# A change to a kernel

A Trainium2 kernel in raw Bass. Each change is traced through the code before it is run; then its result is given, and at the end why.

## The inputs

From the reference program:

~~~python
kernel_name = 'mk_xattn_seq_d4_seqx_r8_f4bdc3'
~~~

The reference program's inputs, by name, type and shape:

~~~text
x: float32 [64, 64, 256]
ctx_1024: float32 [64, 64, 128]
pos_1xS: int32 [1, 64]
mask_BxS2_bk0: bool [64, 64]
mask_BxS_ik0: int32 [64, 64]
L0_xattn_W_mem: float32 [256, 128]
L0_xattn_W_gate: float32 [256, 512]
L0_xattn_b_gate: float32 [256]
L0_xattn_norm_w: float32 [256]
L1_xattn_ln_q_g: float32 [256]
L1_xattn_ln_q_b: float32 [256]
L1_xattn_Wq: float32 [256, 1024]
L1_xattn_Wkv: float32 [128, 2048]
L1_xattn_Wo: float32 [1024, 256]
L1_xattn_attn_gate: float32 [1]
L1_xattn_ln_ff_g: float32 [256]
L1_xattn_ln_ff_b: float32 [256]
L1_xattn_W1: float32 [256, 1024]
L1_xattn_W2: float32 [1024, 256]
L1_xattn_ff_gate: float32 [1]
L2_xattn_ln_in_w: float32 [256]
L2_xattn_ln_post_attn_w: float32 [256]
L2_xattn_ln_post_cross_w: float32 [256]
L2_xattn_v_qkv: float32 [256, 768]
L2_xattn_l_qkv: float32 [256, 768]
L2_xattn_v_dense: float32 [256, 256]
L2_xattn_l_dense: float32 [256, 256]
L2_xattn_cq_w: float32 [256, 128]
L2_xattn_ckv_w: float32 [128, 256]
L2_xattn_cdense_w: float32 [128, 256]
L2_xattn_v_gate: float32 [256, 688]
L2_xattn_v_up: float32 [256, 688]
L2_xattn_v_down: float32 [688, 256]
L2_xattn_l_gate: float32 [256, 688]
L2_xattn_l_up: float32 [256, 688]
L2_xattn_l_down: float32 [688, 256]
L3_xattn_ln_in_w: float32 [256]
L3_xattn_ln_post_attn_w: float32 [256]
L3_xattn_ln_post_cross_w: float32 [256]
L3_xattn_v_qkv: float32 [256, 768]
L3_xattn_l_qkv: float32 [256, 768]
L3_xattn_v_dense: float32 [256, 256]
L3_xattn_l_dense: float32 [256, 256]
L3_xattn_cq_w: float32 [256, 128]
L3_xattn_ckv_w: float32 [128, 256]
L3_xattn_cdense_w: float32 [128, 256]
L3_xattn_v_gate: float32 [256, 688]
L3_xattn_v_up: float32 [256, 688]
L3_xattn_v_down: float32 [688, 256]
L3_xattn_l_gate: float32 [256, 688]
L3_xattn_l_up: float32 [256, 688]
L3_xattn_l_down: float32 [688, 256]
~~~

## The kernel

This version passes the check below. Parts that the changes do not touch are left out, as marked.

~~~python
from contextlib import ExitStack
import numpy as np
import concourse.bass as bass
from concourse import mybir
ALU = mybir.AluOpType
ACT = mybir.ActivationFunctionType
F32 = mybir.dt.float32
BF16 = mybir.dt.bfloat16
I32 = mybir.dt.int32
U8 = mybir.dt.uint8
AX_X = mybir.AxisListType.X
P = 128
B, S, D, E = 64, 64, 256, 128
# ... lines 14 to 17 left out
T = G * S
PAIRS = G // 2
DT = D // P
H = 16
L1_HD, L1_INNER, L1_FF = 64, 1024, 1024
JT = L1_INNER // P
NF = L1_FF // P
HD, CHD = D // H, E // H
# ... lines 26 to 31 stand in the diff
RSQRT_UNIT = 1.5 ** (1 / 7)
RSQRT_SEED = float(0x5F3759DF - (1 << 30) - 3843802)
SLOTS = 4
UNITS = 4
PTS = 4
BANKS = 8
# ... lines 38 to 43 left out
def norm_steps(n, at, h=0, gap=3.0):
    steps = [(at, "squares", n, h), (at + gap, "sums", n, h), (at + 2 * gap, "spread", n, h)]
    if n in (1, 2):
        steps = [(at, "mean", n)] + [(when + 2.0, *step) for when, *step in steps]
    return steps
# ... lines 49 to 55 stand in the diff
    steps = []
    for j in range(JT):
        at, e, key = 17.4 * (j // 2), j % 2, ("l1", 1, j)
        steps += [(at + 2.6 * e, "l1k", j), (at + 2.6 * e + 0.9, "l1q", j), (at + 5.5 + 4.0 * e, "l1v", j),
                  (at + 5.4 + 0.01 * e, "scores", key), (at + 8.0 + 3.5 * e, "prob", key), (at + 13.5 + 7.0 * e, "trans", key),
# ... lines 61 to 63 left out
    end = 8.7 * JT
# ... lines 65 to 67 left out
        for k, (when, step) in enumerate(((0.5, ("trans", ("l1", 1, j))), (2.0, ("pv", ("l1", 1, j))), (5.0, ("wo", j)))):
# ... lines 69 to 78 left out
    at = 9.0
# ... lines 80 to 88 left out
        at = c * i + 1.5
# ... lines 90 to 94 left out
        at = c * (3 + 4 * h + 2.5) + 1.5 + 2.8
        steps += [(at, "dense", n, h), *norm_steps(3 * n - 2, at + 1.2, h, 2.0)[:2], (at + 2.4, "cq", n, h)]
    at = 8 * c + 1.5
# ... lines 98 to 129 left out
def first_use(token):
    return token[1:3] == (0, 0)
def attention_lane(n):
    return q_stage(n)[0] + [(when + q_stage(n)[1], *step) for when, *step in attention_stage(n)[0]]
def global_order():
# ... lines 135 to 138 left out
    (l0, _), (l1, end), (f1, _), (finish, _) = l0_stage(), l1_stage(), f1_stage(), out_stage()
    then((0, 0, l0, (0, 0), (46, 46)), (1, 0, l0, (0, 8), (46, 54)))
    at = next(n for n, (_, token) in enumerate(order) if token == ("memN", 0, 0, 1))
    order.insert(at + 1, (order[at][0], ("table", 0, 0)))
    whole = ((0, 0), (110, 110))
    for turn in range(TURNS):
# ... lines 145 to 149 left out
        then((0, turn, attention_lane(2), *whole), (1, turn, l1, (0, 3), (end - 11, 80), (end, 92)), (1, turn, f1, (0, 92.5), (32, 125)))
# ... lines 151 to 153 left out
        then((1, turn, ffn_stage(3)[0], (0, 0), (45, 45)), (0, turn, finish, (0, 2), (3, 4)), (0, turn + 1, l0, (0, 5), (46, 46)))
    then((1, TURNS - 1, finish, (0, 0), (3, 3)))
    return [(when, token) for when, token in order if token[0] != "weigh" or first_use(token)]
LATE_AT = {3: 0, 5: 1, 6: 3, 8: 4}
# ... lines 158 to 164 stand in the diff
    n = where[0] if where else None
    def chain(*costs):
        return [(engine, cost, k - 1 if k else None) for k, (engine, cost) in enumerate(costs)]
    if step == "scores":
        if kind == "l0":
            return chain(("PE", 1.8), ("DVE", 0.4), ("ACT", 1.2))
        softmax = (("DVE", 1.3), ("ACT", 0.55)) if by_vector(where[0]) else (("DVE", 0.65 if kind != "cross" else 0.85), ("ACT", 2.35))
        return chain(("PE", 0.02 if where[0][2] % 2 else {"l1": 2.0, "self": 1.35, "cross": 1.05}[kind]), *softmax)
# ... lines 173 to 182 left out
    if step == "spread":
        own = chain(("PE", 0.3 if n in HALVED else 0.45), ("DVE", {0: 1.5, 1: 2.45, 2: 2.45, 4: 0.95, 7: 0.95, 5: 1.15, 8: 1.15}.get(n, 1.75)))
        return own + [("POOL", 1.5 if n in HALVED else 2.15, 1)] if n in LATE_AT else own
    if step == "table":
        return [("DVE", 3.3, None), ("PE", 0.4, 0), ("ACT", 0.3, None), ("POOL", 0.1, 0)]
    if step == "rot":
        return [("DVE", 1.45, None), ("POOL", 2.4, None)]
    if step == "keys":
        return [("POOL", 2.15, None)]
    if step == "weigh":
# ... lines 193 to 203 stand in the diff
        "l1h": (("PE", 1.75), ("ACT", 0.55)), "w2": (("PE", 1.75),), "qk": (("PE", 2.2), ("ACT", 0.55)), "rope": (("DVE", 0.9),),
        "v": (("PE", 3.45), ("ACT", 1.5)), "cv": (("PE", 1.05), ("ACT", 0.55)), "ck": (("PE", 0.9), ("ACT", 0.55)), "values": (("ACT", 0.8),),
        "ckeys": (("POOL", 2.15),), "dense": (("PE", 2.5), ("DVE", 0.65)), "cq": (("PE", 0.9), ("ACT", 0.4)), "cdense": (("PE", 1.0), ("DVE", 0.65)),
        "g": (("PE", 2.2), ("ACT", 1.1)), "silu": (("DVE", 0.9), ("POOL", 0.45)), "down": (("PE", 2.2),), "out": (("PE", 0.5), ("ACT", 0.55)),
        "store": (("SP", 3.0),), "load": (("SP", 5.0),)}[step])
BANK_FREE = {"g": 0.55, "sums": 0.25}
def follows(step, turn, where):
    n, last = (where[0], where[-1]) if where else (None, None)
    norm = 3 * n - 3 if step in ("qk", "v") else None
    def of(engine, *names):
        return [(engine, turn, *name) for name in names if not isinstance(name[-1], int) or name[-1] >= 0]
    if step == "load":
        return [] if turn == 0 else [("PE", turn - 1, "pv", ("self", 3, 7)), (None, turn - 1, "store")]
    if step == "masks":
        before = [(None, turn - 1, "store"), (None, turn - 1, "u", 3, FT - 1)] if turn else []
        return of(None, ("load",)) + before
    if step in ("x", "ctx"):
# ... lines 221 to 223 left out
    if step in ("mem", "memN"):
        return of(None, ("x", 0), ("x", 1), ("ctx",))
    if step in ("scores", "prob", "trans", "pv"):
        key = where[0]
# ... lines 228 to 234 left out
        if step in ("trans", "prob"):
# ... lines 236 to 256 left out
    if step == "weigh":
        return of("PE", ("g", n, last - 1)) if last else of("DVE", ("sums", 5 if n == 2 else 8, 0))
    if step == "g":
        return of(None, ("weigh", *where)) + of("DVE", ("spread", 5 if n == 2 else 8, 1)) + of(None, ("silu", n, last - 2)) + of("DVE", ("u", n, last - 2))
# ... lines 261 to 267 stand in the diff
            "l1v": of("PE", ("l0pv", 1)) + (of("PE", ("pv", ("l1", 1, last // 2 * 2 - 3))) if last is not None and last > 3 else []),
            "l1q": of(None, ("spread", 1, 0), ("l1k", last)), "wo": of(None, ("pv", ("l1", 1, (last or 0) | 1))), "res1": of(None, ("wo", JT - 1)),
            "zero_s": of("PE", ("wo", JT - 1)), "res2": of(None, ("w2", NF - 1)), "l1h": of(None, ("spread", 2, 0)) + of("PE", ("w2", (last or 0) - 3)),
            "w2": of(None, ("l1h", last)), "res3": of(None, ("down", n, FT - 1)), "rot": of(None, ("qk", *where), ("rope", n, (last or 0) - 2)),
# ... lines 272 to 274 left out
            "down": of("DVE", ("u", *where)), "out": of(None, ("res3", 3)) + of("POOL", ("u", 3, FT - 1)), "store": of(None, ("out", 1))}[step]
SHARED = ("scores", "prob", "trans")
# ... lines 277 to 285 left out
    return key[0] in TOGETHER and key[2] % 2 == 0
# ... lines 287 to 291 left out
    return step, None if step in SHARED else s, engine
def schedule(nominal):
    place = {token: when - (0.0 if token[0] in BULK else LEAD) for when, token in nominal}
    heads = {}
    for _, token in nominal:
# ... lines 297 to 302 left out
    begin, end, over, ready_at = {}, {}, {}, {}
# ... lines 304 to 308 left out
    def leave(token):
        if token is None:
            return 0.0
        step = token[0]
        if step == "sum":
            return over.get(({"wo": "res1", "w2": "res2", "down": "res3"}[token[2][0]], *token[2][1:]))
        if step == "table":
# ... lines 316 to 321 stand in the diff
            if (token, engine) in begin:
                early = step in BANK_FREE and not (step == "g" and token[4] == FT - 1)
                return begin[token, engine] + BANK_FREE[step] if early else end[token, engine]
        return None
    def inputs(token):
        if token not in ready_at:
            step, s, turn, *where = token
            latest = 0.0
            for engine, t, name, *at in follows(step, turn, where):
                if name == "weigh" and not first_use(token):
                    continue
                other = (name, s if name != "table" else 0, t, *at)
# ... lines 334 to 339 left out
    def slot():
        if len(chunks) < SLOTS:
            return 0.0
        when = end.get((chunks[len(chunks) - SLOTS][1], "PE"))
        return None if when is None else when + LOADED
    def room(token):
        step, s, turn, *where = token
        key = where[0] if where else None
        if step == "weigh":
            return slot()
        if begins_chunk(token):
# ... lines 351 to 357 stand in the diff
            both = 1 if key[0] in PAIRED else 0
            needed = range(max(0, len(units) - UNITS), max(0, len(units) - UNITS + 1 + both))
            if any(("trans", *units[u]) not in orders_set for u in needed):
                return None
            return banks(1 + both)
        if step == "trans":
            if transposed and begins_pair(transposed[-1][2]) and (s, turn, key) != (*transposed[-1][:2], product(transposed[-1][2])):
                return None
            if len(transposed) >= PTS and not used(transposed[-PTS]):
# ... lines 367 to 372 left out
        if step in ("wo", "w2", "down"):
            return 0.0 if accumulation(token) in uses else banks(2)
        return 0.0
    def free_banks():
        return sorted((when, b) for b, when in enumerate(map(leave, holds)) if when is not None)
    def banks(count):
        free = free_banks()
        return free[count - 1][0] if len(free) >= count else None
    def hold(token, b):
        bank_of[token], held_by[token] = b, holds[b]
        holds[b] = token
# ... lines 384 to 400 left out
    while True:
# ... lines 402 to 419 left out
        for (_, _, engine), queue in waiting.items():
# ... lines 421 to 426 left out
        start, _, engine, token, k, at, free = min((f for f in found if f[2] == first[2] and f[0] <= first[0] + SLACK), key=lambda f: f[1])
        step, s, turn, *where = token
        pieces = parts(step, where)
        if pieces[k][2] is None and token not in orders_set:
            orders_set.add(token)
            heads[step, s].pop()
            if step == "l1h" and where[0] % 2 == 0:
                chunks.append((("f1", s, turn, where[0] // 2), ("w2", s, turn, where[0] + 1)))
            elif step == "weigh" or begins_chunk(token):
                chunks.append((("ffn", s, turn, *where), ("down", s, turn, *where)))
            for j, (other, _, follow) in enumerate(pieces):
                if follow is None and j != k:
                    waiting.setdefault(key_of(step, s, other), []).append((token, j, at))
# ... lines 440 to 445 stand in the diff
                    hold(token, free_banks()[0][1])
                elif where[0][2] % 2 == 0:
                    (_, one), (_, other) = free_banks()[:2]
                    hold(token, one)
                    hold((step, s, turn, (*where[0][:2], where[0][2] + 1)), other)
                number[token] = len(units)
                units.append(token[1:])
            if step == "trans":
# ... lines 454 to 473 left out
        for j, (other, _, follow) in enumerate(pieces):
            if follow == k:
                waiting.setdefault(key_of(step, s, other), []).append((token, j, clock[engine]))
        if all((token, other) in end for other, _, _ in pieces):
            over[token] = max(end[token, other] for other, _, _ in pieces)
ORDER, PAUSES, BEGIN, END, BANK, HELD, CHUNK_USES = schedule(global_order())
# ... lines 480 to 486 left out
    for token in ORDER["POOL"]:
# ... lines 488 to 499 left out
TRANS_AT = [token[1:] for token in counted("trans")]
TRANS = numbered(TRANS_AT)
# ... lines 502 to 515 left out
        self.sem, self.per_turn = sem, per_turn
# ... lines 517 to 520 left out
def xattn_kernel(nc, a, out):
# ... lines 522 to 527 left out
    def sem(name):
        return ctx.enter_context(nc.semaphore(name))
    def pair(name, per_turn):
        return [Signal(sem(f"{name}_{x}"), per_turn) for x in "ab"]
# ... lines 532 to 559 left out
    PT = sb("PT", [P, PTS, T])
# ... lines 561 to 569 left out
        st = Stream()
        st.xT = sb(f"xT_{x}", [P, DT, T])
        st.ctxT = sb(f"ctxT_{x}", [P, T])
        st.xs = sb(f"xs_{x}", [P, 2, DT, T])
        st.xn, st.xv = st.xs[:, 0], st.xs[:, 1]
        st.masks = sb(f"masks_{x}", [P, 2, T], BF16)
        st.all, st.is_v = st.masks[:, 0, :], st.masks[:, 1, :]
        media = sb(f"media_{x}", [P, PAIRS * S // 2])
        st.media_bias = media[:, :].bitcast(BF16).rearrange("p (a s) -> p a s", s=S)
        raw = sb(f"media_raw_{x}", [2, PAIRS * S // 4])
        st.media_words = raw[:, :].bitcast(I32)
        st.media_raw = raw[:, :].bitcast(U8).rearrange("p (a s) -> p a s", s=S)
        norm = sb(f"norm_{x}", [P, 16])
        st.minus_half_var, st.rstd, st.step_a, st.step_b = (norm[:, k * PAIRS:(k + 1) * PAIRS] for k in range(4))
        st.arena = sb(f"arena_{x}", [P, 7168])
# ... lines 585 to 593 left out
        st.x_raw = part(A_VS, PAIRS, D)
        st.ctx_raw = part(A_VS + 1024, PAIRS, E)
        st.types_raw = st.arena[:, A_VS + 1536:A_VS + 2048].bitcast(I32)
        st.memT = part(A_QK, DT, T)
        st.memN = part(A_QK + 1024, 2, 2, D)
        st.l1_k = part(A_K, 4, T)
        st.l1_v = part(A_QK, 2, G, 2, S)
        st.l1_q = part(A_VS, 4, T)
        st.l1_att = st.xv
        st.l1_hid = part(A_K, 3, T)
        st.kbd = part(A_K, 2, 2, 8 * S)
        st.v_self = part(A_VS, G, 8, 32)
        st.v_cross = part(A_VC, 2, 2, 8, 32)
        st.qk = part(A_QK, 4, T)
        st.silu_g = part(A_K, 2, T)
        st.hid_l = part(A_K + 1024, 2, T)
        st.hid_v = part(A_QK, 2, T)
        st.g_copy = part(A_QK + 1024, 2, T)
        st.out_rows = part(A_K, PAIRS, D)
        streams.append(st)
    banks = [pb(f"bank{k}") for k in range(BANKS)]
# ... lines 615 to 619 left out
    chunk_loaded = [sem(f"chunk{k}_loaded") for k in range(SLOTS)]
# ... lines 621 to 629 left out
    l0_ctx_ready, gate_ready = pair("l0_ctx_ready", 2), pair("gate_ready", 2)
# ... lines 631 to 640 left out
    wo_done, hid_ready, w2_done = pair("wo_done", JT), pair("hid_ready", NF), pair("w2_done", NF)
    qk_ready, turned, cosined, sined, roped = (pair(name, 8) for name in ("qk_ready", "turned", "cosined", "sined", "roped"))
    v_ready, kbd_built = pair("v_ready", 4), pair("kbd_built", 32)
# ... lines 644 to 650 stand in the diff
        return banks[BANK[token]]
    def full(token):
# ... lines 653 to 655 left out
    def emptied(token):
# ... lines 657 to 670 left out
        last = where[-1] if where else 0
# ... lines 672 to 686 left out
        if step in ("cv", "ck"):
# ... lines 688 to 694 left out
        if step in ("g", "u"):
# ... lines 696 to 702 left out
    def pt_freed(unit):
        s, turn, key = unit
        if key[0] == "l0":
            return filled(("l0pv", s, turn, 1))
        return pv_done, PV[s, turn, product(key)] + 1
    def taken(use):
        s, turn, key = use
        if key[0] == "l1":
            return o_taken[s].at(turn, key[2] + 1)
        return o_taken[s].at(turn, JT + 12 * (key[1] - 2) + (8 if key[0] == "cross" else 0) + key[2] + 1)
# ... lines 713 to 727 stand in the diff
        return w_ring[:, n % SLOTS, :], (chunk_loaded[n % SLOTS], count)
    def f1_weights(ring):
# ... lines 730 to 766 left out
    with nc.Block() as block:
        @block.sync
        def _(q):
# ... lines 770 to 784 left out
            def resident(k, dst, src):
                q.dma_start(dst, src).then_inc(w_loaded[k], 16)
            def load_chunk(*key):
                ring, _ = chunk(*key)
# ... lines 789 to 797 left out
                here = chunk_loaded[n % SLOTS]
                if key[0] == "f1":
                    c = key[3]
                    w_1, w_2 = f1_weights(ring)
                    q.dma_start(w_1, tiles(a["L1_W1"])[:, :, 2 * c * P:2 * (c + 1) * P]).then_inc(here, 16)
                    q.dma_start(w_2, tiles(a["L1_W2"])[:, 2 * c:2 * c + 2, :]).then_inc(here, 16)
                    return
                layer, j = key[3:]
                rows = P if j < FT - 1 else FR
                into, down = ffn_weights(ring)
                if not first_use(key):
                    q.wait_ge(*kept_at(layer, j))
                    for dst, src in zip(rarer(rare_share(ring), j), rarer(scratch[FT * (layer - 2) + j], j)):
                        q.dma_start(dst, src).then_inc(here, 16)
# ... lines 812 to 818 stand in the diff
            load(1, 0)
            resident(1, w_kv[:, :], a["L1_Wkv"])
# ... lines 821 to 825 left out
            for token in ORDER["SP"][:SLOTS]:
# ... lines 827 to 836 left out
            for step, *where in ORDER["SP"][SLOTS:]:
# ... lines 838 to 841 left out
                elif step == "keep":
                    n, j = where[2:]
                    ring, _ = chunk("ffn", *where)
                    q.wait_ge(weighed, FT * (n - 2) + j + 1)
                    for dst, src in zip(rarer(scratch[FT * (n - 2) + j], j), rarer(rare_share(ring), j)):
                        q.dma_start(dst, src).then_inc(kept_at(n, j)[0], 16)
# ... lines 848 to 858 left out
        def _(pe):
# ... lines 860 to 865 left out
            def fill(token):
                if HELD[token] is not None:
                    pe.wait_ge(*emptied(HELD[token]))
                pause(token, bank(token))
                return bank(token)
# ... lines 871 to 884 left out
            def scores(s, turn, key):
# ... lines 886 to 889 left out
                if key[0] in PAIRED:
                    other = ("scores", s, turn, (*key[:2], key[2] + 1))
                    if HELD[other] is not None:
                        pe.wait_ge(*emptied(HELD[other]))
# ... lines 894 to 959 left out
            def values(s, turn, key):
# ... lines 961 to 966 left out
                if key[0] == "l1":
                    i = key[2]
                    other = ("pv", s, turn, (*key[:2], i - 1))
                    if HELD[other] is not None:
                        pe.wait_ge(*emptied(HELD[other]))
# ... lines 972 to 999 left out
            def accumulate(token, begins):
                if begins:
                    for m in range(DT):
                        if HELD["sum", m, accumulation(token)] is not None:
                            pe.wait_ge(*emptied(HELD["sum", m, accumulation(token)]))
                return sums(token)
            def stages(every):
                for token in ORDER["PE"]:
# ... lines 1008 to 1046 left out
                        scores(s, turn, *where)
                    if step == "trans":
                        transposes(s, turn, *where)
# ... lines 1050 to 1065 stand in the diff
                        b = fill(token)
                        for k in range(DT):
                            mm(b[:, :], w_gate[:, k, m * P:(m + 1) * P], st.xT[:, k, :], start=(k == 0), stop=False)
                        pe.wait_ge(*l0_ctx_ready[s].at(turn, 2))
                        for k in range(DT):
                            last = mm(b[:, :], w_gate[:, DT + k, m * P:(m + 1) * P], st.xv[:, k, :], start=False, stop=(k == DT - 1))
# ... lines 1072 to 1123 left out
                    if step == "wo":
                        j = where[0]
                        pe.wait_ge(*o_taken[s].at(turn, j + 1))
                        acc = accumulate(token, j == 0)
# ... lines 1128 to 1143 left out
                    if step == "w2":
                        j = where[0]
                        ring, _ = chunk("f1", s, turn, j // 2)
                        pe.wait_ge(*hid_ready[s].at(turn, j + 1))
                        acc = accumulate(token, j == 0)
# ... lines 1149 to 1152 left out
                    if step == "qk":
                        n, i = where
                        b = fill(token)
                        if turn == 0 and i == 0:
                            pe.wait_ge(w_weighed, n - 1)
# ... lines 1158 to 1191 left out
                    if step == "dense":
                        n, h = where
                        half = span(4, h)
# ... lines 1195 to 1202 left out
                    if step == "cq":
                        n, h = where
                        b = fill(token)
                        pe.wait_ge(*emptied(("dense", s, turn, n, h)))
# ... lines 1207 to 1217 left out
                    if step in ("g", "u"):
# ... lines 1219 to 1223 left out
                        if step == "g":
                            pe.wait_ge(*((weighed, FT * (n - 2) + j + 1) if first_use(token) else there))
# ... lines 1226 to 1231 left out
                        for k in range(DT):
                            for to, of in sides:
                                mm(to, of["l"][:, k, 0:rows], st.xn[:, k, :], start=(k == 0), stop=(not every and k == DT - 1))
                        for k in range(DT):
                            for to, of in sides:
                                if every:
                                    last = mm(to, of["v"][:, k, 0:rows], st.xv[:, k, :], start=False, stop=(k == DT - 1))
                                else:
                                    last = mm(by_batch(to)[:, :, LATE:S], of["v"][:, k, 0:rows], by_batch(st.xv[:, k, :])[:, :, LATE:S],
                                              start=False, stop=(k == DT - 1), skip_group_check=True)
# ... lines 1242 to 1260 stand in the diff
                                last = mm(by_batch(acc[m][:, :])[:, :, LATE:S], wv, by_batch(hv)[:, :, LATE:S],
                                          start=False, stop=(j == FT - 1), skip_group_check=True)
                        last.then_inc(down_done[s].sem, 1)
                    if step == "out":
                        i = where[0]
                        b = fill(token)
# ... lines 1267 to 1274 left out
            mm(first[1][:, 0:1], ones[0:S, :], PT[0:S, 0, 256:257], start=True, stop=True).then_inc(s_early, 1)
# ... lines 1276 to 1283 left out
        def _(act):
            A = nc.scalar.activation
            def constant(dst, src, done):
                act.dma_start(dst, src).then_inc(done, 16)
# ... lines 1288 to 1302 left out
            for token in ORDER["ACT"]:
                step, s, turn, *where = token
                st = streams[s]
                if step == "table":
                    act.wait_ge(s_const, 16 * CONSTS)
                    A(gate_scalars[:, :], gate_scalars[:, :], ACT.Tanh).then_inc(s_tanh, 1)
                if step == "x":
                    m = where[0]
                    act.wait_ge(*filled(token))
                    A(st.xT[:, m, :], bank(token)[:, :], ACT.Copy).then_inc(xT_loaded[s].sem, 1)
                if step == "ctx":
                    act.wait_ge(*filled(token))
                    A(st.ctxT[:, :], bank(token)[:, :], ACT.Copy).then_inc(xT_loaded[s].sem, 1)
                if step == "mem":
# ... lines 1317 to 1319 left out
                    A(st.memT[:, where[0], :], bank(token)[:, :], ACT.Identity, scale=D ** -0.5).then_inc(mem_ready[s].sem, 1)
                if step == "scores":
                    key = where[0]
                    u = UNIT[s, turn, key]
                    if by_vector(key):
                        v = Ebuf[:, u % UNITS, 0:width(key) * S]
                        act.wait_ge(lowered, LOWER[s, turn, key] + 1)
                        if key[0] == "cross":
                            act.wait_ge(*rstd_ready[s].at(turn, RUN[scale_of(key)] + 1))
                            A(v, v, ACT.Exp, scale=query_scale(st, key)).then_inc(exped, 1)
                        else:
                            A(v, v, ACT.Exp).then_inc(exped, 1)
# ... lines 1332 to 1336 left out
                    if u >= UNITS:
                        act.wait_ge(pt_full, TRANS[UNIT_AT[u - UNITS]] + 1)
# ... lines 1339 to 1343 left out
                if step == "trans":
                    key = where[0]
                    t = TRANS[s, turn, key]
                    act.wait_ge(pt_full, t + 1)
                    if t >= PTS:
                        act.wait_ge(*pt_freed(TRANS_AT[t - PTS]))
                    A(PT[:, t % PTS, 0:width(key) * S], bank(token)[:, 0:width(key) * S], ACT.Copy).then_inc(pt_ready, 1)
                if step == "l0pv":
# ... lines 1352 to 1359 stand in the diff
                    act.wait_ge(*mask_step[s].at(turn, 3))
                    act.wait_ge(*filled(token))
                    A(st.xn[:, m, :], bank(token)[:, :], ACT.Tanh, scale=0.5, bias=gain("L0_b_gate", m)).then_inc(gate_ready[s].sem, 1)
                if step == "squares":
# ... lines 1364 to 1367 left out
                    if n in HALVED:
                        act.wait_ge(*res_done[s].at(turn, RES_AT[n] + h + 1))
                        A(sq[:, :, 0:HALF], st.xT[:, :, span(n, h)], ACT.Square).then_inc(sq_ready, 2)
                    else:
                        for m in range(DT):
# ... lines 1373 to 1379 left out
                            A(sq[:, m, :], src[:, m, :], ACT.Square).then_inc(sq_ready, 1)
                if step == "l1k":
# ... lines 1382 to 1387 left out
                    A(st.l1_k[:, j % 4, :], bank(token)[:, :], ACT.Copy).then_inc(l1_k_ready[s].sem, 1)
                if step == "l1q":
                    j = where[0]
                    act.wait_ge(*filled(token))
                    A(st.l1_q[:, j % 4, :], bank(token)[:, :], ACT.Identity, scale=L1_HD ** -0.5).then_inc(l1_q_ready[s].sem, 1)
                if step == "l1h":
# ... lines 1394 to 1397 left out
                    A(st.l1_hid[:, j % 3, :], bank(token)[:, :], ACT.Gelu).then_inc(hid_ready[s].sem, 1)
                if step == "qk":
# ... lines 1400 to 1402 left out
                    A(st.qk[:, where[1], :], bank(token)[:, :], ACT.Copy).then_inc(qk_ready[s].sem, 1)
                if step == "v":
# ... lines 1405 to 1409 left out
                    for r in range(2):
                        for e in range(2):
                            src = b[64 * r:64 * r + 64, :].rearrange("p (c h e d) -> p c h e d", c=2, h=8, e=2)[:, :, :, e, :]
                            dst = st.v_self[64 * e:64 * e + 64, 4 * i + r:4 * i + r + 3:2, :, 16 * e:16 * e + 16]
                            last = A(dst, src, ACT.Copy)
                    last.then_inc(v_ready[s].sem, 1)
                if step == "cv":
# ... lines 1417 to 1419 left out
                    A(st.qk[:, 2, :], bank(token)[:, :], ACT.Copy).then_inc(cv_ready[s].sem, 1)
                if step == "ck":
# ... lines 1422 to 1424 left out
                    A(st.qk[:, 1, :], bank(token)[:, :], ACT.Copy).then_inc(ck_ready[s].sem, 1)
                if step == "cq":
# ... lines 1427 to 1429 left out
                    A(st.qk[:, 0, span(4, h)], bank(token)[:, 0:HALF], ACT.Identity, scale=CHD ** -0.5).then_inc(cq_ready[s].sem, 1)
                if step == "values":
# ... lines 1432 to 1436 left out
                    for e in range(2):
                        rows = slice(64 * e, 64 * e + 64)
                        src = st.qk[rows, 2, p * P:(p + 1) * P].rearrange("p (r h f d) -> p r h f d", r=2, h=4, f=2)
                        dst = st.v_cross[rows, p % 2, :, :, :].rearrange("p r (h f) c -> p r h f c", f=2)
                        for f in range(2):
                            last = A(dst[:, :, :, f, 16 * f + 8 * e:16 * f + 8 * e + 8], src[:, :, :, f, :], ACT.Copy)
# ... lines 1443 to 1456 stand in the diff
                        act.wait_ge(*sv_ready[s].at(turn, k - 1))
                    act.wait_ge(*g_ready[s].at(turn, k + 1))
                    A(st.silu_g[0:rows, j % 2, :], st.g_copy[0:rows, j % 2, :], ACT.Tanh, scale=0.5).then_inc(th_ready[s].sem, 1)
                if step == "out":
# ... lines 1461 to 1463 left out
                    A(st.out_rows[:, 2 * i:2 * i + 2, :], bank(token)[:, :].rearrange("p (q d) -> p q d", d=D), ACT.Copy
                      ).then_inc(out_ready[s].sem, 1)
        @block.vector
        def _(dve):
# ... lines 1468 to 1474 left out
            V.tensor_scalar(is_one, PT[0:S, 0, 0:S].bitcast(I32), 1.0, None, ALU.is_equal).then_inc(s_early, 1)
            dve.wait_ge(s_early, 2)
            V.tensor_tensor(PT[0:S, 0, 128:128 + LATE], is_one[:, 0:LATE], is_one[:, 1:LATE + 1], ALU.mult).then_inc(s_early, 1)
            dve.wait_ge(s_early, 3)
            V.reduce_sum(PT[0:S, 0, 256:257], PT[0:S, 0, 128:128 + LATE], AX_X).then_inc(s_early, 1)
            dve.wait_ge(s_early, 5)
            V.tensor_copy(early[:, 1:2].bitcast(I32), first[1][:, 0:1]).then_inc(s_early, 1)
            for token in ORDER["DVE"]:
# ... lines 1483 to 1536 left out
                if step == "scores":
# ... lines 1538 to 1542 left out
                    V.reduce_max(minus_max[:, u % UNITS, 0:g], cells(bank(token)[:, 0:g * S]), AX_X, negate=True).then_inc(maxed, 1)
                    if by_vector(key):
                        if u >= UNITS:
                            dve.wait_ge(pt_full, TRANS[UNIT_AT[u - UNITS]] + 1)
# ... lines 1547 to 1612 left out
                if step == "spread":
# ... lines 1614 to 1621 left out
                    dst, ready = {0: (st.xT, x0_ready), 1: (st.xn, normed),
# ... lines 1623 to 1631 left out
                    if n in LATE_AT:
                        dve.wait_ge(*xn_ready[s].at(turn, XN_AT[n] + 2 * h + 2))
                        V.tensor_tensor(late(st.xv[:, :, at]), late(st.xn[:, :, at]), late(both(st.is_v[:, at])), ALU.mult).then_inc(xv_late[s].sem, 1)
                if step == "l1v":
                    j, b = where[0], bank(token)
                    if j == 0:
                        dve.wait_ge(*filled(("l0pv", s, turn, 1)))
# ... lines 1639 to 1644 left out
                if step == "pv":
                    key = where[0]
                    if key[0] == "l1":
                        dve.wait_ge(pv_done, PV[s, turn, key] + 1)
                        for j in (key[2] - 1, key[2]):
                            if j >= 2:
                                dve.wait_ge(*wo_done[s].at(turn, j - 1))
                            V.tensor_copy(st.l1_att[:, j % 2, :], bank((step, s, turn, (*key[:2], j)))[:, :]).then_inc(o_taken[s].sem, 1)
# ... lines 1653 to 1659 left out
                    if key[0] == "cross":
                        p = key[2] // 2
                        dve.wait_ge(pv_done, PV[s, turn, key] + 1)
                        V.tensor_copy(st.xv[:, 0, p * P:(p + 1) * P], bank(token)[:, 0:P]).then_inc(o_taken[s].sem, 1)
# ... lines 1664 to 1687 left out
                if step in ("dense", "cdense"):
                    v = st.xT[:, :, span(4, where[1])]
                    dve.wait_ge(*filled(token))
# ... lines 1691 to 1704 stand in the diff
                        dve.wait_ge(*filled(token))
                        up = bank(token)[0:rows, :]
                    else:
                        dve.wait_ge(*g_ready[s].at(turn, k + 1))
                        up = st.g_copy[0:rows, 1 - j % 2, :]
# ... lines 1710 to 1715 left out
                    hv = by_batch(st.hid_v[0:rows, j % 2, :])[:, :, LATE:S]
                    V.scalar_tensor_tensor(out=hv, in0=hv, scalar=0.5, in1=by_batch(up)[:, :, LATE:S],
                                           op0=ALU.mult, op1=ALU.mult).then_inc(hv_late[s].sem, 1)
                if step == "res3":
                    n = where[0]
                    dve.wait_ge(*down_done[s].at(turn, FT * (n - 1)))
                    for m in range(DT):
                        V.tensor_tensor(st.xT[:, m, :], sums(("down", s, turn, n))[m][:, :], st.xT[:, m, :], ALU.add).then_inc(res_done[s].sem, 1)
        @block.gpsimd
        def _(pool):
            G_ = nc.gpsimd
            for s in range(STREAMS):
                G_.memset(streams[s].arena[:, A_VC:A_VC + 1024], 0.0)
            for token in ORDER["POOL"]:
# ... lines 1730 to 1734 left out
                if step == "prob":
# ... lines 1736 to 1739 left out
                    G_.tensor_tensor(v, v, row_rcp[:, n % 3, 0:g].unsqueeze(2).broadcast_to([P, g, S]), ALU.mult).then_inc(probs_ready, 1)
                if step == "zero_s":
                    pool.wait_ge(*wo_done[s].at(turn, JT))
                    G_.memset(st.arena[:, A_VS:A_VS + 2048], 0.0).then_inc(v_zeroed[s].sem, 1)
                    if turn == 0 and s == 0:
                        for n in (2, 3):
# ... lines 1746 to 1749 left out
                            for of in (w_qkv, w_dense):
                                rare, other = of[n, "v"][:, :, :], of[n, "l"][:, :, :]
                                last = G_.tensor_tensor(rare, rare, other, ALU.subtract)
                            last.then_inc(w_weighed, 1)
# ... lines 1754 to 1761 left out
                if step == "rot":
# ... lines 1763 to 1765 left out
                    G_.tensor_tensor(v, v, cos_sin[:, 0, :].unsqueeze(1).broadcast_to([P, G, S]), ALU.mult).then_inc(cosined[s].sem, 1)
                if step == "keys":
# ... lines 1768 to 1770 left out
                    for t in range(2):
                        pool.wait_ge(*roped[s].at(turn, 4 * (n - 2) + (2 * t + 1 if p == 0 else 4)))
                        G_.tensor_tensor(*self_blocks(st, t, p), ALU.mult).then_inc(kbd_built[s].sem, 1)
                if step == "ckeys":
# ... lines 1775 to 1777 left out
                    before = ("self", n, 5 + 2 * p) if p < 2 else ("cross", n, 2 * p - 3)
                    pool.wait_ge(scores_ready, UNIT[s, turn, before] + 1)
                    for r in range(2):
                        G_.tensor_tensor(*cross_blocks(st, p, r), ALU.mult).then_inc(kbd_built[s].sem, 1)
                if step == "weigh":
                    n, j = where
                    rows = P if j < FT - 1 else FR
                    ring, there = chunk("ffn", s, turn, n, j)
                    into, down = ffn_weights(ring)
                    pool.wait_ge(*there)
# ... lines 1788 to 1797 stand in the diff
                    G_.tensor_tensor(by_batch(st.hid_v[0:rows, j % 2, :])[:, :, LATE:S], by_batch(st.silu_g[0:rows, j % 2, :])[:, :, LATE:S],
# ... lines 1799 to 1805 stand in the diff
                    G_.tensor_tensor(by_batch(st.hid_v[0:rows, j % 2, :])[:, :, 0:LATE], by_batch(st.hid_l[0:rows, j % 2, :])[:, :, 0:LATE],
                                     by_batch(st.is_v[0:rows, :])[:, :, 0:LATE], ALU.mult).then_inc(hv_early[s].sem, 1)
    ctx.close()
def kernel(**inputs):
# ... lines 1810 to 1812 left out
    rows = {"x": np.asarray(inputs["x"]).reshape(B * S, D), "ctx": np.asarray(inputs["ctx_1024"]).reshape(B * S, E),
            "types": np.asarray(inputs["mask_BxS_ik0"]).reshape(B * S), "positions": np.asarray(inputs["pos_1xS"]),
            "media_mask": np.ascontiguousarray(inputs["mask_BxS2_bk0"]).view(np.int32),
            "L0_W_memT": np.asarray(inputs["L0_xattn_W_mem"]).T, "L0_W_gateT": np.asarray(inputs["L0_xattn_W_gate"]).T}
# ... lines 1817 to 1820 left out
    half = HD // 2
    turn = np.zeros((P, P), np.float32)
# ... lines 1823 to 1843 left out
~~~

## The check

Each version is built for the chip and then run in the instruction-level simulator with its race detector on. The run must end, and the outputs must be finite and agree with the reference within bounds. A version can fail by a data race, a semaphore race, a deadlock, NaN or inf, wrong values, a read of memory that it has not written, or a refusal by the build. The simulator fills memory that was never written with NaN and refuses most reads of bytes that still belong to an earlier tile. The race detector takes semaphore waits and drains, with what follows from them, as order. Queue order serves between TensorE's matmuls and transposes, except in the row-tile case below; on another engine it does not order a compute instruction's write after an earlier compute instruction's read, whatever the distance. It also counts as data races, when nothing orders them, two engines on one PSUM bank and 32-partition quadrant, reads included; two matmuls from different row tiles of one tiling mode into one bank and quadrant; and two Pool instructions in which different Q7 cores both read or both write the same 16 partitions, the cores being counted from each operand's start partition. A wait on an engine's compute instruction covers its earlier compute instructions. Most reads of SBUF or PSUM bytes last written under another tensor's name are refused, padding included.

## Change 1, to the kernel above

~~~diff
--- before.py
+++ after.py
@@ -26,6 +26,7 @@
 FF = 688
 FT = -(-FF // P)
 FR = FF - (FT - 1) * P
+TWICE = P // 2 + FR
 LATE = 48
 NEG = -3.3e38
 EPS_RMS, EPS_LN = 1e-6, 1e-5
@@ -49,7 +50,7 @@
 def l0_stage():
     steps = [(0, "load"), (0, "masks"), (0, "x", 0), (0.5, "x", 1), (1.0, "ctx"), (3.0, "mem", 0), (3.9, "mem", 1),
              (4.8, "memN", 0), (5.7, "memN", 1), (7.0, "scores", ("l0", 0)), (9.5, "prob", ("l0", 0)),
-             (12.0, "trans", ("l0", 0)), (14.0, "l0pv", 0), (15.0, "l0pv", 1), (17.0, "gate", 0),
+             (12.0, "trans", ("l0", 0)), (15.0, "l0pv", 1), (17.0, "gate", 0),
              (20.5, "gate", 1), (22.0, "fuse", 0), (24.0, "fuse", 1)]
     return steps + norm_steps(0, 26.0) + norm_steps(1, 36.0), 46.0
 def l1_stage():
@@ -158,7 +159,7 @@
 FILL_STEPS = ("x", "ctx", "mem", "memN", "l0pv", "gate", "mean", "sums", "spread", "l1k", "l1v", "l1q", "l1h",
               "qk", "v", "cv", "ck", "cq", "dense", "cdense", "g", "u", "out")
 FILLER, HOP, SLACK, LEAD, REACH = 0.3, 0.2, 0.1, 10.0, 80.0
-LOADED = 10.0
+LOADED = 6.0
 BULK = ("g", "silu", "u", "down", "l1h", "w2")
 def parts(step, where):
     kind = where[0][0] if where and isinstance(where[0], tuple) else None
@@ -193,11 +194,13 @@
         return [("POOL", 1.7, None)]
     if step == "u":
         return chain(*(() if where[1] == FT - 1 else (("PE", 2.2),)), ("DVE", 1.0), ("POOL", 1.4))
+    if step == "down" and where[1] == FT - 1:
+        return chain(("PE", 1.1))
     if step == "g" and where[1] == FT - 1:
-        return chain(("PE", 2.2), ("ACT", 1.75))
+        return chain(("PE", 2.2), ("ACT", 2.9))
     return chain(*{
         "masks": (("DVE", 2.2),), "x": (("PE", 0.5), ("ACT", 0.55)), "ctx": (("PE", 0.5), ("ACT", 0.55)),
-        "mem": (("PE", 0.9), ("ACT", 0.6)), "memN": (("PE", 1.0), ("DVE", 0.65)), "l0pv": (("PE", 1.0), ("ACT", 0.55)),
+        "mem": (("PE", 0.9), ("ACT", 0.6)), "memN": (("PE", 1.0), ("DVE", 0.65)), "l0pv": (("PE", 1.0), ("ACT", 1.1)),
         "zero_s": (("POOL", 1.8),), "gate": (("PE", 3.45), ("ACT", 0.6)),
         "fuse": (("DVE", 1.4),), "mean": (("PE", 1.75), ("DVE", 1.4)), "l1k": (("PE", 0.9), ("ACT", 0.55)), "l1v": (("PE", 1.05), ("DVE", 0.65)),
         "l1q": (("PE", 1.75), ("ACT", 0.55)), "wo": (("PE", 1.75),), "res1": (("DVE", 1.45),), "res2": (("DVE", 1.45),), "res3": (("DVE", 1.35),),
@@ -261,7 +264,7 @@
     if step == "u":
         return of(None, ("silu", *where)) + of("PE", ("down", n, last - 2)) + of("POOL", ("u", n, last - 2)) + (of("DVE", ("u", n, last - 1)) if last == FT - 1 else [])
     return {"l0pv": of(None, ("trans", ("l0", 0)), ("memN", 0), ("memN", 1)),
-            "gate": of(None, ("l0pv", 0), ("l0pv", 1)), "fuse": of(None, ("gate", 0), ("gate", 1)),
+            "gate": of(None, ("l0pv", 1)), "fuse": of(None, ("gate", 0), ("gate", 1)),
             "mean": of(None, ("spread", 0, 0) if n == 1 else ("res1",)), "sums": of(None, ("squares", *where)),
             "spread": of(None, ("sums", *where)),
             "l1k": of(None, ("ctx",)) + (of("PE", ("scores", ("l1", 1, (last - 4) | 1))) if last is not None and last > 3 else []),
@@ -316,6 +319,8 @@
             return over.get(token)
         if step == "pv":
             return end.get(((*token[:3], product(token[3])), "DVE"))
+        if step == "l0pv":
+            return end.get(((*token[:3], 1), "ACT"))
         if step in ("spread", "scores"):
             return end.get((token, "DVE" if step == "spread" or by_vector(token[3]) else "ACT"))
         for engine in ("DVE", "ACT"):
@@ -351,7 +356,7 @@
             there, free = slot(), banks(1)
             return None if there is None or free is None else max(there, free)
         if step in FILL_STEPS and parts(step, where)[0][0] == "PE":
-            return banks(1)
+            return banks(2 if step == "l0pv" else 1)
         if step == "scores":
             if units and units[-1][2][0] in PAIRED and units[-1][2][2] % 2 == 0:
                 return 0.0 if key[0] in PAIRED and units[-1] == (s, turn, (*key[:2], key[2] - 1)) else None
@@ -440,6 +445,8 @@
             if engine == "PE":
                 pauses[token] = int(max(0.0, at - max(clock["PE"], free)) / FILLER)
             if (step in FILL_STEPS or step == "trans") and engine == "PE":
+                if step == "l0pv":
+                    hold((step, s, turn, 0), free_banks()[1][1])
                 hold(token, free_banks()[0][1])
             if step == "scores":
                 if where[0][0] not in PAIRED:
@@ -644,7 +651,7 @@
     cv_ready, ck_ready, cq_ready, vc_ready = pair("cv_ready", 2), pair("ck_ready", 2), pair("cq_ready", 4), pair("vc_ready", 8)
     g_ready, th_ready, silu_ready, h_ready = (pair(name, 2 * FT) for name in ("g_ready", "th_ready", "silu_ready", "h_ready"))
     sv_ready, hv_late, hv_early, down_done = (pair(name, 2 * FT) for name in ("sv_ready", "hv_late", "hv_early", "down_done"))
-    w_weighed, weighed = sem("w_weighed"), sem("weighed")
+    w_weighed, weighed, w_halves = sem("w_weighed"), sem("weighed"), sem("w_halves")
     kept = [sem(f"kept{k}") for k in range(SLOTS)]
     out_ready = pair("out_ready", 2)
     def bank(token):
@@ -713,15 +720,15 @@
     def sums(token):
         return [banks[BANK["sum", m, accumulation(token)]] for m in range(DT)]
     def loads(key):
-        return 2 if key[0] == "f1" else 6 if first_use(key) or key[4] == FT - 1 else 4
+        return 2 if key[0] == "f1" else (8 if key[4] == FT - 1 else 6 if first_use(key) else 4)
     def kept_at(n, j):
         m = CHUNKS["ffn", 0, 0, n, j]
         before = [c for c, k in CHUNKS.items() if c[0] == "ffn" and first_use(c) and k <= m and k % SLOTS == m % SLOTS]
-        return kept[m % SLOTS], sum(16 * (3 if c[4] == FT - 1 else 1) for c in before)
+        return kept[m % SLOTS], sum(16 * (4 if c[4] == FT - 1 else 1) for c in before)
     def rarer(v, j):
         if j < FT - 1:
             return [v]
-        return [v[:, m, :].rearrange("p (k n) -> p k n", k=DT)[:, :, 0:FR] for m in range(2)] + [v[0:FR, 2, :]]
+        return [v[:, m, :].rearrange("p (k n) -> p k n", k=DT)[:, :, 0:FR] for m in range(2)] + [v[64 * t:64 * t + FR, 2, :] for t in range(2)]
     def chunk(*key):
         n = CHUNKS[key]
         count = sum(16 * loads(c) for c, m in CHUNKS.items() if m <= n and m % SLOTS == n % SLOTS)
@@ -812,7 +819,8 @@
                 for e in "lv" if first_use(key) else "l":
                     q.dma_start(into["g"][e][:, :, 0:rows], tiles(a[f"L{layer}_{e}_gate"])[:, :, j * P:j * P + rows]).then_inc(here, 16)
                     q.dma_start(into["u"][e][:, :, 0:rows], tiles(a[f"L{layer}_{e}_up"])[:, :, j * P:j * P + rows]).then_inc(here, 16)
-                    q.dma_start(down[e][0:rows, :], a[f"L{layer}_{e}_down"][j * P:j * P + rows, :]).then_inc(here, 16)
+                    for t in range(2 if j == FT - 1 else 1):
+                        q.dma_start(down[e][64 * t:64 * t + rows, :], a[f"L{layer}_{e}_down"][j * P:j * P + rows, :]).then_inc(here, 16)
             load(0, 0)
             resident(0, w_mem[:, :], a["L0_W_memT"])
             resident(0, w_gate[:, :, :], tiles(a["L0_W_gateT"]))
@@ -1050,16 +1058,20 @@
                     if step == "pv":
                         values(s, turn, *where)
                     if step == "l0pv":
-                        e, t = where[0], TRANS[s, turn, ("l0", 0)]
-                        b = fill(token)
+                        t, other = TRANS[s, turn, ("l0", 0)], (step, s, turn, 0)
+                        b = fill(token)
+                        if HELD[other] is not None:
+                            pe.wait_ge(*emptied(HELD[other]))
                         pe.wait_ge(pt_ready, t + 1)
                         pe.wait_ge(*memN_ready[s].at(turn, 2))
                         for m in range(DT):
                             for i in range(2):
                                 for r in range(2):
                                     to, at = m * D + i * P + r * S, i * P + r * S
-                                    last = mm(b[:, to:to + S], st.memN[64 * e:64 * e + 64, i, r, m * P:(m + 1) * P],
-                                              PT[64 * e:64 * e + 64, t % PTS, at:at + S], start=True, stop=True)
+                                    for e, half in enumerate((bank(other), b)):
+                                        rows = slice(64 * e, 64 * e + 64)
+                                        last = mm(half[:, to:to + S], st.memN[rows, i, r, m * P:(m + 1) * P],
+                                                  PT[rows, t % PTS, at:at + S], start=True, stop=True)
                         last.then_inc(full(token), 1)
                     if step == "gate":
                         m = where[0]
@@ -1242,19 +1254,19 @@
                         last.then_inc(full(token), 1)
                     if step == "down":
                         n, j = where
-                        rows = P if j < FT - 1 else FR
                         ring, _ = chunk("ffn", s, turn, n, j)
                         w = ffn_weights(ring)[1]
                         pe.wait_ge(*h_ready[s].at(turn, FT * (n - 2) + j + 1))
                         acc = accumulate(token, j == 0)
+                        at = [slice(0, P)] * DT if j < FT - 1 else [slice(64 * m, 64 * m + FR) for m in range(DT)]
                         for m in range(DT):
-                            mm(acc[m][:, :], w["l"][0:rows, m * P:(m + 1) * P], st.hid_l[0:rows, j % 2, :],
+                            mm(acc[m][:, :], w["l"][at[m], m * P:(m + 1) * P], st.hid_l[at[m], j % 2, :],
                                start=(j == 0), stop=(not every and j == FT - 1), skip_group_check=True)
                         pe.wait_ge(*hv_late[s].at(turn, FT * (n - 2) + j + 1))
                         if every:
                             pe.wait_ge(*hv_early[s].at(turn, FT * (n - 2) + j + 1))
                         for m in range(DT):
-                            wv, hv = w["v"][0:rows, m * P:(m + 1) * P], st.hid_v[0:rows, j % 2, :]
+                            wv, hv = w["v"][at[m], m * P:(m + 1) * P], st.hid_v[at[m], j % 2, :]
                             if every:
                                 last = mm(acc[m][:, :], wv, hv, start=False, stop=(j == FT - 1), skip_group_check=True)
                             else:
@@ -1352,8 +1364,9 @@
                     if turn:
                         act.wait_ge(*xv_early[s].at(turn, 0))
                     act.wait_ge(*filled(token))
-                    dst = st.xv[:, :, :].rearrange("p m (i e c) -> p m i e c", i=2, e=2)[:, :, :, where[0], :]
-                    A(dst, bank(token)[:, :].rearrange("p (m i c) -> p m i c", m=DT, i=2), ACT.Copy).then_inc(l0_ctx_ready[s].sem, 1)
+                    for e in range(2):
+                        dst = st.xv[:, :, :].rearrange("p m (i e c) -> p m i e c", i=2, e=2)[:, :, :, e, :]
+                        A(dst, bank((step, s, turn, e))[:, :].rearrange("p (m i c) -> p m i c", m=DT, i=2), ACT.Copy).then_inc(l0_ctx_ready[s].sem, 1)
                 if step == "gate":
                     m = where[0]
                     act.wait_ge(s_setup, 8)
@@ -1443,14 +1456,18 @@
                     last.then_inc(vc_ready[s].sem, 1)
                 if step == "g":
                     n, j = where
-                    rows, k = P if j < FT - 1 else FR, FT * (n - 2) + j
+                    rows, k = P if j < FT - 1 else TWICE, FT * (n - 2) + j
                     if j >= 2:
                         act.wait_ge(*silu_ready[s].at(turn, k - 1))
                     act.wait_ge(*filled(token))
-                    taken_out = A(st.g_copy[0:rows, j % 2, :], bank(token)[0:rows, :], ACT.Copy)
-                    if j == FT - 1:
+                    if j < FT - 1:
+                        taken_out = A(st.g_copy[:, j % 2, :], bank(token)[:, :], ACT.Copy)
+                    else:
+                        for t in range(2):
+                            A(st.g_copy[64 * t:64 * t + FR, j % 2, :], bank(token)[0:FR, :], ACT.Copy)
                         act.wait_ge(*silu_ready[s].at(turn, k))
-                        taken_out = A(st.g_copy[0:rows, 1 - j % 2, :], bank(token)[64:64 + rows, :], ACT.Copy)
+                        for t in range(2):
+                            taken_out = A(st.g_copy[64 * t:64 * t + FR, 1 - j % 2, :], bank(token)[64:64 + FR, :], ACT.Copy)
                     taken_out.then_inc(g_ready[s].sem, 1)
                     if j >= 2:
                         act.wait_ge(*h_ready[s].at(turn, k - 1))
@@ -1691,14 +1708,14 @@
                     V.tensor_tensor(v, bank(token)[:, :].rearrange("p (m c) -> p m c", m=DT), v, ALU.add).then_inc(res_done[s].sem, 1)
                 if step == "silu":
                     n, j = where
-                    rows, k = P if j < FT - 1 else FR, FT * (n - 2) + j
+                    rows, k = P if j < FT - 1 else TWICE, FT * (n - 2) + j
                     v = st.silu_g[0:rows, j % 2, :]
                     dve.wait_ge(*th_ready[s].at(turn, k + 1))
                     V.scalar_tensor_tensor(out=v, in0=v, scalar=1.0, in1=st.g_copy[0:rows, j % 2, :],
                                            op0=ALU.add, op1=ALU.mult).then_inc(silu_ready[s].sem, 1)
                 if step == "u":
                     n, j = where
-                    rows, k = P if j < FT - 1 else FR, FT * (n - 2) + j
+                    rows, k = P if j < FT - 1 else TWICE, FT * (n - 2) + j
                     v = st.silu_g[0:rows, j % 2, :]
                     dve.wait_ge(*silu_ready[s].at(turn, k + 1))
                     if j < FT - 1:
@@ -1788,10 +1805,18 @@
                     for of in "gu":
                         rare, other = (into[of][e][:, :, 0:rows] for e in "vl")
                         G_.tensor_tensor(rare, rare, other, ALU.subtract)
-                    G_.tensor_tensor(down["v"][0:rows, :], down["v"][0:rows, :], down["l"][0:rows, :], ALU.subtract).then_inc(weighed, 1)
+                    last = G_.tensor_tensor(down["v"][0:rows, :], down["v"][0:rows, :], down["l"][0:rows, :], ALU.subtract)
+                    if j == FT - 1:
+                        last.then_inc(w_halves, 1)
+                        pool.wait_ge(w_halves, n - 1)
+                        rare, other = (down[e][64:TWICE, :] for e in "vl")
+                        last = G_.tensor_tensor(rare, rare, other, ALU.subtract)
+                    last.then_inc(weighed, 1)
+                    if j == FT - 1:
+                        pool.wait_ge(weighed, FT * (n - 1))
                 if step == "silu":
                     n, j = where
-                    rows, k = P if j < FT - 1 else FR, FT * (n - 2) + j
+                    rows, k = P if j < FT - 1 else TWICE, FT * (n - 2) + j
                     pool.wait_ge(*silu_ready[s].at(turn, k + 1))
                     if j >= 2:
                         pool.wait_ge(*down_done[s].at(turn, k - 1))
@@ -1799,7 +1824,7 @@
                                      by_batch(st.is_v[0:rows, :])[:, :, LATE:S], ALU.mult).then_inc(sv_ready[s].sem, 1)
                 if step == "u":
                     n, j = where
-                    rows, k = P if j < FT - 1 else FR, FT * (n - 2) + j
+                    rows, k = P if j < FT - 1 else TWICE, FT * (n - 2) + j
                     pool.wait_ge(*h_ready[s].at(turn, k + 1))
                     if j >= 2:
                         pool.wait_ge(*down_done[s].at(turn, k - 1))
~~~

### Trace

1. The hunks, in order.
   - `TWICE = P // 2 + FR`: FF=688, FT=6, FR=48, so TWICE=112.
   - `l0_stage` drops token `l0pv 0`.
   - `LOADED` 10→6. Costs of `down`, `g` and `l0pv` change.
   - `follows`: `gate` names only `l0pv 1`.
   - `leave`, `room` and the hold code: `l0pv` takes two banks.
   - New semaphore `w_halves`.
   - `loads`, `kept_at`, `rarer`: DMA counts and shapes of chunk j=5. `load_chunk` loads the down rows twice, at partitions 0 and 64.
   - PE `l0pv` fills two banks. PE `down` j=5 uses rows 0:48 for m=0 and 64:112 for m=1.
   - ACT `l0pv` empties two banks. ACT `g` j=5 makes four copies.
   - DVE and Pool `silu`/`u` cover 112 rows at j=5. Pool `weigh` j=5 adds a subtraction on rows 64:112.

2. Scheduler side of `l0pv`. `banks(2)` requires two free banks. `hold((step, s, turn, 0), free_banks()[1][1])` takes the second. `leave` of that token is `end.get(((*token[:3], 1), "ACT"))`, still None, so that bank leaves the free list. `free_banks()[0][1]` then gives the first. The two banks are distinct, and both are released at the end of the ACT part. `BANK` and `HELD` have an entry for token 0 through `hold`.

3. PE `l0pv`. `fill(token)` waits for the holder of bank `b`, and `pe.wait_ge(*emptied(HELD[other]))` for the holder of the other. Does interleaving e=0 (rows 0:64) with e=1 (rows 64:128) put two row tiles into one bank? e=0 writes only `bank(other)` and e=1 only `b`, so each bank sees one row tile. Every matmul has `start=True, stop=True` and nothing accumulates, so the clearing of written-bits costs nothing. The column ranges are m*256+i*128+r*64: 0, 64, 128, ... 448, eight of 64, which fill 512. Operands `memN[rows]` and `PT[rows]` start on the same partition. The single increment on the last matmul covers earlier ones: the Trainium skill's TensorE page says matmuls complete in program order, so one increment on the last tile is sound.

4. ACT `l0pv`. It waits once for `filled(token)`, then two copies, e=0 and e=1, each increment `l0_ctx_ready` by 1. That is two per turn, as `pair("l0_ctx_ready", 2)` and PE's `at(turn, 2)` want. The turn guard `xv_early` stands before both writes. A later holder of either bank waits by `emptied`, whose body is left out; counts 1 and 2 still arrive in the order e=0, e=1. Is `filled` upset by token 0, which has a bank but no increment? Its numbering is left out. The printed uses name only token 1: `pt_freed`, the DVE `l1v` wait and the ACT wait. Paired `pv` tokens are likewise held without being filled on their own, though on other semaphores. No printed line shows a fault.

5. DMA counts. First use of j=5: for each of l and v, g + u + two down = 4, total 8; `loads` gives 8. Later use: l is 4, and `rarer` yields a gate piece, an up piece and 2 down pieces = 4, total 8. First use of j<5: 3+3=6; later 3+1=4. `kept_at` counts 4 DMAs for j=5, and `keep` issues 4 by the same `rarer`. The scratch rows 0:48 and 64:112 that are read back are those written. All counts match.

6. Pool `weigh`, j=5. The operands of the new subtraction start at partition 64, so cores 0, 1, 2 serve partitions 64 to 111. The previous g/u subtractions span 128 partitions with cores 4 to 6 there. Is that a conflict between Q7 cores? `last.then_inc(w_halves, 1)` then `pool.wait_ge(w_halves, n - 1)`: n=2 waits for 1, n=3 for 2. Only first uses are weighed, so each n increments once, and all earlier Pool work is covered. Afterwards `pool.wait_ge(weighed, FT * (n - 1))` waits for 6, then 12, which is reached only with this instruction's increment after five (eleven) others. Later Pool instructions are ordered behind it. The single `weighed` increment, on the later subtraction, covers both halves. Both semaphores have Pool increments only. The rows 64:112 of l and v come from the doubled DMAs, inside the count `pool.wait_ge(*there)` waits for. The keep DMA waits for `weighed`, j=5 included.

7. ACT `g`, j=5, k=5 (n=2). Slot 1 of `g_copy` is rewritten after `silu_ready` reaches k-1=4, meaning silu of j=3 is done. That silu waited for `th_ready`, so the tanh of j=3 has read it too. Slot 0 is rewritten after `silu_ready` 5, meaning j=4 is done. This wait precedes both slot 0 copies. `g_ready` is raised by the last of four copies, and the tanh waits for k+1 before reading. PSUM sources 0:48 and 64:112 go to SBUF starts 0 and 64, 48 partitions each; starts lie on quadrant boundaries.

8. Rows 48:63 between the halves. Tanh, silu and u now read them. Were they written? Slot 1 rows 48:63 hold g of j=3, written as `st.g_copy[:, j % 2, :]`; slot 0 rows hold g of j=4. Both belong to the same arena tensor and are finite. `silu_g` rows 0:112 are written by the tanh first. PE reads only 0:48 and 64:112 of `hid_l`, `hid_v` and the weights, so the mixed values in 48:63 and the unfilled ring rows never enter a sum.

9. Values of the mirrored half. `g_copy[64:112, 1]` is g rows 0:48; `g_copy[64:112, 0]` is bank rows 64:112, the up product; `g_copy[0:48, 0]` is the same. The silu and u instructions on 0:112 therefore give equal results in both halves. `w["l"][64:112, 128:256]` is the second load of the same down rows. Each m sums over 48 products once, as before.

10. Race check of the wider rows. Pool `silu` j=5 writes `hid_v` slot 1 after `down_done` k-1, so down of j=3 has ended. ACT's tanh into `silu_g` slot 1 still waits for `h_ready` and `sv_ready` at k-1. The DVE lines 1710 to 1715 that write `hid_l` are left out, but whole-instruction waits do not depend on the row count. Two SBUF inputs of each DVE instruction start at partition 0, the same quadrant. Pool operands there start at 0, so core k serves its own 16.

11. PE `down`, j=5. acc[0] receives row tile 0, acc[1] row tile 64, in separate banks; the l and v matmuls of one m share a tile. The j=4 matmuls on acc[1] used 128 rows, a different tiling mode that overlaps those rows, so the rule for two row tiles of one mode is not met. Is an order lost there? The TensorE page states that matmuls start and complete in program order. The skill's PSUM page names different row tiles of one tiling mode into one bank and quadrant as the hazard. `down_done` on the last matmul then covers both banks.

12. Schedule. `LOADED` and the costs move tokens, while waits come from the resulting orders. The dropped token is named in no printed `follows` entry; lines 236 to 256 are left out. `chain(("PE", 1.1))` unpacks properly. ACT at j=5 waits for silu j=4, whose own wait is for the earlier tanh, so these two waits alone close no cycle.

13. Weighing. The riskiest new access is the Pool subtraction from partition 64, closed by `pool.wait_ge(w_halves, n - 1)` before and `pool.wait_ge(weighed, FT * (n - 1))` after. Next are the split row tiles of `down` on acc[0] and acc[1], closed by separate banks. The remainder is the left-out bookkeeping of `filled` and `emptied`. The printed lines point to a pass.

Verdict before the run: it passes the check (chance of passing: 82 in 100).

### Result

The version passed the check. It also gave the right result on a Trainium2 chip.

## Why change 1 passed

A near version failed with a data race:

~~~text
RaceCondition: Serialization hazard (Pool instruction with Q7 core 4 reading SBUF partitions 64-79 then Pool instruction with Q7 core 0 reading SBUF partitions 64-79): the earlier instruction is Pool instruction #133 and engine Pool is only synchronized with Pool instructions through #126 when the current instruction issues; two Q7 cores both reading, or both writing, the same 16 SBUF partitions at the same time can corrupt data and hang the Pool engine (seen on trn2 hardware). Make the Pool engine wait for the earlier instruction's completion before it issues the current one.
Earlier instruction:
[cut]
~~~

From that version to this one:

~~~diff
--- before.py
+++ after.py
@@ -652,5 +652,5 @@
     g_ready, th_ready, silu_ready, h_ready = (pair(name, 2 * FT) for name in ("g_ready", "th_ready", "silu_ready", "h_ready"))
     sv_ready, hv_late, hv_early, down_done = (pair(name, 2 * FT) for name in ("sv_ready", "hv_late", "hv_early", "down_done"))
-    w_weighed, weighed = sem("w_weighed"), sem("weighed")
+    w_weighed, weighed, w_halves = sem("w_weighed"), sem("weighed"), sem("w_halves")
     kept = [sem(f"kept{k}") for k in range(SLOTS)]
     out_ready = pair("out_ready", 2)
@@ -1806,8 +1806,13 @@
                         rare, other = (into[of][e][:, :, 0:rows] for e in "vl")
                         G_.tensor_tensor(rare, rare, other, ALU.subtract)
-                    for t in range(2 if j == FT - 1 else 1):
-                        rare, other = (down[e][64 * t:64 * t + rows, :] for e in "vl")
+                    last = G_.tensor_tensor(down["v"][0:rows, :], down["v"][0:rows, :], down["l"][0:rows, :], ALU.subtract)
+                    if j == FT - 1:
+                        last.then_inc(w_halves, 1)
+                        pool.wait_ge(w_halves, n - 1)
+                        rare, other = (down[e][64:TWICE, :] for e in "vl")
                         last = G_.tensor_tensor(rare, rare, other, ALU.subtract)
                     last.then_inc(weighed, 1)
+                    if j == FT - 1:
+                        pool.wait_ge(weighed, FT * (n - 1))
                 if step == "silu":
                     n, j = where
~~~

The easiest break is the new Pool subtraction of the second half of the down rows, `(down[e][64:TWICE, :] for e in "vl")`. The Q7 cores are counted from the operand's start partition. Here cores 0, 1 and 2 therefore serve partitions 64-79, 80-95 and 96-111. The g and u subtractions just before it start at partition 0 over 128 partitions, so there cores 4, 5 and 6 serve those same groups. Queue order does not hold the cores together.

Two waits keep them apart. `pool.wait_ge(w_halves, n - 1)` follows the increment on the rows 0:48 subtraction and covers all earlier Pool work. `pool.wait_ge(weighed, FT * (n - 1))` (6, then 12) holds back later Pool instructions until the shifted one is done.

The near version ran both halves in `for t in range(2 if j == FT - 1 else 1)` with neither wait. Its message names core 4 and then core 0 both reading partitions 64-79, with Pool synchronized only through #126 while #133 was still open. #133 is likely a g or u subtraction, since the rows 0:48 subtraction never reaches partition 64. That is what the first wait prevents. The pair behind the second wait appears in no message; removing that wait alone is not run. The deciding rule comes from the message and the check's text.

The trace in hindsight. Step 6 decided it: it set cores 0 to 2 against cores 4 to 6 on partitions 64 to 111 and closed both sides with the `w_halves` and `weighed` waits. Step 4 rested on the left-out bodies of `filled` and `emptied`, step 10 on left-out DVE lines, and step 12 partly on left-out `follows` entries. The pass settles these for the simulator, along with the mixed tiling modes in step 11. The chip run shows a right result, but it does not by itself prove each ordering. The recount holds: 8 DMAs for the last chunk on either use, 4 kept, and 112 rows.

To carry over. When a Pool compute instruction is added whose operands start at a partition other than 0, count its Q7 cores from that start. Check for a wait or an explicit drain both before it and after it, against Pool neighbours that put other cores on the same 16 partitions, where both read or both write them.
